# A change to a kernel

A Trainium2 kernel in raw Bass. Each change is traced through the code before it is run; then its result is given, and at the end why.

## The inputs

From the reference program:

~~~python
kernel_name = 'mk_gps_d1_gnn_r32_e59c22'
~~~

The reference program's inputs, by name, type and shape:

~~~text
x: float32 [50000, 256]
src: int32 [50000]
dst: int32 [50000]
edge_attr_64: float32 [50000, 64]
L0_gnn_W_edge: float32 [64, 64]
L0_gnn_W_n2m: float32 [128, 256]
L0_gnn_Wq: float32 [128, 128]
L0_gnn_bq: float32 [128]
L0_gnn_Wk: float32 [128, 128]
L0_gnn_bk: float32 [128]
L0_gnn_Wv: float32 [128, 128]
L0_gnn_bv: float32 [128]
L0_gnn_We: float32 [128, 64]
L0_gnn_Wskip: float32 [128, 128]
L0_gnn_bskip: float32 [128]
L0_gnn_Wbeta: float32 [1, 384]
L0_gnn_W_m2n: float32 [256, 128]
L0_mix_wq: float32 [256, 256]
L0_mix_bq: float32 [256]
L0_mix_wk: float32 [256, 256]
L0_mix_bk: float32 [256]
L0_mix_wv: float32 [256, 256]
L0_mix_bv: float32 [256]
L0_mix_wo: float32 [256, 256]
L0_mix_bo: float32 [256]
L0_ffn_weight: float32 [256, 256]
L0_ffn_bias: float32 [256]
~~~

## The kernel

This version passes the check below. Parts that the changes do not touch are left out, as marked.

~~~python
from contextlib import ExitStack
import concourse.bass as bass
from concourse import mybir
F32 = mybir.dt.float32
F32R = mybir.dt.float32r
BF16 = mybir.dt.bfloat16
I32 = mybir.dt.int32
ALU = mybir.AluOpType
ACT = mybir.ActivationFunctionType
AX_X = mybir.AxisListType.X
P = 128
N, D = 50000, 256
E, R = 50000, 64
C, H = 128, 4
HC = C // H
MH = 8
MC = D // MH
DC = D // P
T = 4
U = T * P
NU = -(-N // U)
LAST = N - U
DUP = (NU - 1) * U - LAST
EPS = 1e-5
# ... lines 25 to 34 stand in the diff
        self.i, self.k, self.total, self.cycle, self.apart = i, k, total, cycle, apart
        self.j = cycle * i + k
        self.s = k % 2
        self.static = isinstance(i, int)
    def slot(self, n):
        return self.k % n
    def back(self, n):
        k = (self.k - n) % self.cycle
        return Step(self.i + (self.k - n - k) // self.cycle, k, self.total, self.cycle, self.apart)
    def ahead(self, n):
        return self.back(-n)
    def wait_count(self, eng, semaphore, value):
        wait = eng.wait_ge(semaphore, value)
        if self.apart is not None:
# ... lines 49 to 53 left out
    def wait(self, eng, semaphore, per_step=1):
        self.wait_count(eng, semaphore, (self.j + 1) * per_step)
    def wait_free(self, eng, semaphore, per_step=1, slots=2):
        if not self.static or self.j >= slots:
            self.wait_count(eng, semaphore, (self.j - slots + 1) * per_step)
# ... lines 59 to 77 left out
def unit_rows(dram, st):
    if st.last():
        return dram[LAST:LAST + U, :]
    if st.static:
        return dram[st.j * U:(st.j + 1) * U, :]
    return dram[bass.ds(st.j * U, U), :]
# ... lines 84 to 87 left out
def half_rows(dram, st):
    u = half_unit(st)
    if st.static:
        first = LAST if u == NU - 1 else u * U
        rows = dram[first:first + U, :]
    else:
        rows = dram[bass.ds(u * U, U), :]
    return rows.rearrange("(p h t) d -> h p t d", h=2, t=2)[st.s]
class Split:
    def __init__(self, t, name, shape):
        self.high, self.low = t.sb(name + "_high", shape, F32R), t.sb(name + "_low", shape, F32R)
    def fill(self, nc, dve, frm, semaphore, done):
        nc.vector.tensor_copy(self.high[:], frm).then_inc(semaphore, 1)
        dve.wait_ge(semaphore, done + 1)
        nc.vector.tensor_tensor(self.low[:], frm, self.high[:], ALU.subtract).then_inc(semaphore, 1)
def split_matmul(nc, out, lhs, rhs, cols, row, start, stop):
    nc.tensor.matmul(out, lhs.low[cols], rhs.high[row], start=start, stop=False)
    nc.tensor.matmul(out, lhs.high[cols], rhs.low[row], start=False, stop=False)
    return nc.tensor.matmul(out, lhs.high[cols], rhs.high[row], start=False, stop=stop)
class Tools:
# ... lines 108 to 110 left out
    def sb(self, name, shape, dt=F32):
        return self.ctx.enter_context(self.nc.sbuf_tensor(name, shape, dt))
    def psum(self, name, shape, dt=F32):
        return self.ctx.enter_context(self.nc.psum_tensor(name, shape, dt))
    def sem(self, name):
        semaphore = self.ctx.enter_context(self.nc.semaphore(name))
        self.numbers.append(semaphore.num)
        return semaphore
    def clear(self):
        numbers = sorted(self.numbers)
        firsts = [n for n in numbers if n - 1 not in numbers]
        lasts = [n for n in numbers if n + 1 not in numbers]
        with self.nc.Block() as block:
            @block.gpsimd
            def _(pool):
                for first, last in zip(firsts, lasts):
                    pool.sem_clear(range(first, last + 1))
    def sems(self, *names):
# ... lines 129 to 139 stand in the diff
        t = Tools(nc, ctx)
        n2m_nat = t.sb("n2m_nat", [P, D])
        kvqs_nat = t.sb("kvqs_nat", [P, 4, P])
        we_nat = t.sb("we_nat", [P, R])
        wedge_nat = t.sb("wedge_nat", [R, 2, R])
        m2n_nat = t.sb("m2n_nat", [P, DC, P])
        ffn_nat = t.sb("ffn_nat", [P, DC, D])
        ffn_mean = t.sb("ffn_mean", [P, DC])
        ffn_less = t.sb("ffn_less", [P, DC])
        ffn_mid = t.sb("ffn_mid", [P, DC, D])
        weT = t.sb("weT", [R, C])
        skipT = t.sb("skipT_nat", [P, C])
        mixq, mixk = t.sb("mixq_nat", [P, DC, D]), t.sb("mixk_nat", [P, DC, D])
        b_k = t.sb("b_k", [P, D])
        b_rows = t.sb("b_rows", [P, 3, D])
        b_first = t.sb("b_first", [P, 3, D])
        b_second = t.sb("b_second", [P, 3, D])
        b_high = t.sb("b_high", [P, 3, D], F32R)
        b_round = t.sb("b_round", [P, 3, D], F32R)
        b_low = t.sb("b_low", [P, 3, D])
        two_rows = t.sb("two_rows", [P, 1])
        wbeta = t.sb("wbeta", [P, 3, C])
        src_i = t.sb("src_i", [NU, U], I32)
        dst_i = t.sb("dst_i", [NU, U], I32)
        prev_i = t.sb("prev_i", [NU, 1], I32)
        next_i = t.sb("next_i", [NU, 1], I32)
        src_f = t.sb("src_f", [NU, U])
# ... lines 167 to 173 stand in the diff
        psA = t.psum("setup_psA", [P, 512])
        psB = t.psum("setup_psB", [P, 512])
        psC = t.psum("setup_psC", [P, 512])
        psD = t.psum("setup_psD", [P, 512])
        psE = t.psum("setup_psE", [P, 512])
        psF = t.psum("setup_psF", [P, 512])
        psG = t.psum("setup_psG", [P, 512])
        psH = t.psum("setup_psH", [P, 512])
        weights_in, index_in, edges_filled, const_set, const_done = t.sems(
            "weights_in", "index_in", "edges_filled", "const_set", "const_done")
# ... lines 184 to 189 stand in the diff
        loads = [
            (n2m_nat[:], A["L0_gnn_W_n2m"]),
            (we_nat[:], A["L0_gnn_We"]),
            (wedge_nat[:, 0, :], A["L0_gnn_W_edge"]),
            (wedge_nat[:, 1, :], A["L0_gnn_W_edge"]),
            (m2n_nat[:], A["L0_gnn_W_m2n"].rearrange("(c p) m -> p c m", c=DC)),
            (ffn_nat[:], A["L0_ffn_weight"].rearrange("(c p) i -> p c i", c=DC)),
            (mixq[:], A["L0_mix_wq"].rearrange("(c p) o -> p c o", c=DC)),
            (mixk[:], A["L0_mix_wk"].rearrange("(c p) o -> p c o", c=DC)),
            (K.mixv[:], A["L0_mix_wv"].rearrange("(c p) o -> p c o", c=DC)),
            (K.mixo[:], A["L0_mix_wo"].rearrange("(c p) o -> p c o", c=DC)),
            (wbeta[:].rearrange("p a c -> p (a c)"), A["L0_gnn_Wbeta"].to_broadcast([P, 3 * C])),
        ]
        for n, w in enumerate(("Wk", "Wv", "Wq", "Wskip")):
# ... lines 204 to 212 left out
        src, dst = A["src"], A["dst"]
        index_loads = [
            (src_i[0:NU - 1, :], units(src)), (src_i[NU - 1:NU, :], row_of(src[LAST:N])),
            (dst_i[0:NU - 1, :], units(dst)), (dst_i[NU - 1:NU, :], row_of(dst[LAST:N])),
            (prev_i[1:NU - 1, :], dst[U - 1:(NU - 2) * U].rearrange("(u e) -> u e", e=1)[::U]),
            (prev_i[NU - 1:NU, :], row_of(dst[LAST - 1:LAST])),
            (next_i[0:NU - 1, :], dst[U:(NU - 1) * U + 1].rearrange("(u e) -> u e", e=1)[::U]),
        ]
        with nc.Block() as block:
            @block.sync
            def _(sp):
                sp.wait_ge(edges_filled, 2)
                for to, frm in index_loads:
# ... lines 226 to 233 stand in the diff
            def _(pool):
                nc.gpsimd.memset(K.edgeT[:], 0.0).then_inc(edge_zero, 1)
                nc.gpsimd.memset(prev_i[:], -1).then_inc(edges_filled, 1)
                nc.gpsimd.memset(next_i[:], -1).then_inc(edges_filled, 1)
                nc.gpsimd.memset(K.ident[:], 1.0).then_inc(const_set, 1)
                nc.gpsimd.memset(K.head_mask[:], 1.0).then_inc(const_set, 1)
                nc.gpsimd.memset(sel_w[:], 0.0).then_inc(const_set, 1)
                nc.gpsimd.memset(sel_m[:], 1.0).then_inc(const_set, 1)
                nc.gpsimd.memset(K.not_done[:], 1.0).then_inc(const_set, 1)
                nc.gpsimd.memset(K.last_unit[:], 1.0).then_inc(const_set, 1)
                nc.gpsimd.memset(K.neg_half[:], -0.5).then_inc(const_set, 1)
                nc.gpsimd.memset(K.minus_one[:], -1.0).then_inc(const_set, 1)
                pool.wait_ge(const_set, 8)
                nc.gpsimd.affine_select(out=K.ident[:], in_=K.ident[:], compare_op=ALU.is_equal, fill=0.0,
                                        base=0, pattern=[[-1, P]], channel_multiplier=1).then_inc(const_done, 1)
                mask = K.head_mask[:].rearrange("p (g e) -> p g e", e=MC)
                nc.gpsimd.affine_select(out=mask, in_=mask, compare_op=ALU.is_ge, fill=0.0, base=0,
                                        pattern=[[-MC, P // MC], [0, MC]],
                                        channel_multiplier=1).then_inc(const_set, 1)
                pool.wait_ge(const_set, 9)
                nc.gpsimd.affine_select(out=mask, in_=mask, compare_op=ALU.is_ge, fill=0.0, base=MC - 1,
                                        pattern=[[MC, P // MC], [0, MC]],
                                        channel_multiplier=-1).then_inc(const_done, 1)
                sel = sel_w[:].rearrange("h (g c) -> h g c", c=HC)
                for part in range(3):
                    nc.gpsimd.affine_select(out=sel, in_=sel, compare_op=ALU.not_equal, fill=1.0, base=-part * H,
                                            pattern=[[-1, H], [0, HC]], channel_multiplier=1).then_inc(sel_set, 1)
# ... lines 261 to 267 stand in the diff
                pool.wait_ge(edge_set, 1)
                nc.gpsimd.iota(K.pos_cols[:, NU - 1, T:2 * T], [[P, T]], base=LAST, channel_multiplier=1)
                nc.gpsimd.affine_select(out=K.not_done[:], in_=K.not_done[:], compare_op=ALU.is_ge, fill=0.0,
                                        base=-(DUP // T), pattern=[[0, 1]],
                                        channel_multiplier=1).then_inc(const_done, 1)
                for col, op in ((0, ALU.is_equal), (1, ALU.not_equal)):
                    nc.gpsimd.affine_select(out=K.last_unit[:, col:col + 1], in_=K.last_unit[:, col:col + 1],
                                            compare_op=op, fill=0.0, base=-(NU - 1), pattern=[[0, 1]],
# ... lines 276 to 281 stand in the diff
                nc.vector.tensor_copy(dst_f[:, 0:1], prev_i[:])
                nc.vector.tensor_copy(dst_f[:, U + 1:U + 2], next_i[:]).then_inc(dst_ready, 1)
                dve.wait_ge(dst_ready, 1)
                nc.vector.tensor_tensor(K.same[:], dst_f[:, 1:U + 2], dst_f[:, 0:U + 1],
                                        ALU.is_equal).then_inc(vec, 1)
                dve.wait_ge(vec, 1)
                nc.vector.tensor_scalar(K.pen[:], K.same[:], -1.0, BIG, ALU.add, ALU.mult).then_inc(vec, 1)
                nc.vector.tensor_scalar(keep[:], K.same[:, 1:U + 1], float(NOWHERE), None,
                                        ALU.mult).then_inc(vec, 1)
                dve.wait_ge(vec, 3)
                nc.vector.tensor_tensor(row_f[:], keep[:], dst_f[:, 1:U + 1], ALU.add).then_inc(rows_ready, 1)
                dve.wait_ge(cols_turned, 3)
                for cols, ps in ((K.src_cols[:], psE), (K.dst_cols[:], psF), (K.pos_cols[:, :, 0:T], psG)):
                    nc.vector.tensor_copy(cols.rearrange("p u t -> p t u"),
# ... lines 296 to 342 left out
            def _(pe):
# ... lines 344 to 361 left out
                pe.wait_ge(ffn_centred, 2 + DC)
                for i in range(DC):
                    for o in range(DC):
                        mm = nc.tensor.transpose(psC[:, i * D + o * P:i * D + (o + 1) * P],
                                                 ffn_mid[:, o, i * P:(i + 1) * P], K.ident[:])
                mm.then_inc(weights_turned, 1)
                pe.wait_ge(weT_ready, 1)
                pe.wait_ge(skip_nat, 1)
                for c in range(DC):
                    mm = nc.tensor.matmul(psD[:, P + c * C:P + (c + 1) * C], n2m_nat[:, c * P:(c + 1) * P], skipT[:],
                                          start=True, stop=True)
                mm.then_inc(skip_done, 1)
                nc.tensor.matmul(psH[:, 0:C], wedge_nat[:].rearrange("p a r -> p (a r)"), weT[:], start=True, stop=True
# ... lines 375 to 380 stand in the diff
                nc.scalar.copy(K.n2mT[:].rearrange("p c m -> p (c m)"), psB[:, 0:D]).then_inc(n2m_copied, 1)
                act.wait_ge(edgeT_ready, 1)
                act.wait_ge(edge_zero, 1)
                for half in range(2):
                    rows = slice(half * R, (half + 1) * R)
                    nc.scalar.copy(K.edgeT[rows, half, :], psH[rows, 0:C])
        t.clear()
def row_of(v):
    return v.rearrange("(a n) -> a n", a=1)
def project(nc, A, K):
    with ExitStack() as ctx:
        t = Tools(nc, ctx)
        xt = [t.sb(f"pj_x{s}", [P, T, D]) for s in range(4)]
        xn = [t.sb(f"pj_xn{s}", [P, T, D]) for s in range(2)]
        bn = [t.sb(f"pj_bn{s}", [P, T, 6]) for s in range(2)]
        mv = [t.sb(f"pj_mv{s}", [P, T, 2]) for s in range(2)]
        ve = [t.sb(f"pj_ve{s}", [P, T]) for s in range(2)]
        mr = [t.sb(f"pj_mr{s}", [P, T, 2]) for s in range(2)]
# ... lines 399 to 405 stand in the diff
        x_in, tabs_out = t.slots("pj_x_in", 4), t.slots("pj_tabs_out")
        pos_out, pos_done = K.project_pos_out, t.sem("pj_pos_done")
        bn_done, mv_done, ve_done, pow_done, mr_done, xn_done, stat_done = t.sems(
            "pj_bn_done", "pj_mv_done", "pj_ve_done", "pj_pow_done", "pj_mr_done", "pj_xn_done", "pj_stat_done")
        T_done, T_copied, m_done, m_high, m_low, p_done, p_added = t.sems(
            "pj_T_done", "pj_T_copied", "pj_m_done", "pj_m_high", "pj_m_low", "pj_p_done", "pj_p_added")
        def tiles(dram, st):
            return unit_rows(dram, st).rearrange("(p t) d -> p t d", t=T)
        def kv_of(st):
            return pr[st.s][:, 0:2 * T * C].rearrange("p (t d) -> p t d", t=T)
        def q_of(st):
            return pr[st.s][:, 2 * T * C:3 * T * C].rearrange("p (t d) -> p t d", t=T)
        with nc.Block() as block:
            @block.sync
            def _(sp):
                def load(st):
                    st.wait_free(sp, xn_done, T, slots=4)
                    sp.dma_start(xt[st.slot(4)][:], tiles(A["x"], st)).then_inc(x_in[st.slot(4)], 16)
                def body(st):
# ... lines 425 to 428 left out
                        load(st.ahead(2))
                    done = st.back(5)
                    if done.valid():
                        done.wait(sp, p_added, T)
                        if done.last():
                            done.back(1).wait_dma(sp, tabs_out, 2)
                        sp.dma_start(tiles(K.kv_tab, done), kv_of(done)).then_inc(tabs_out[done.s], 16)
                        sp.dma_start(tiles(K.q_tab, done), q_of(done)).then_inc(tabs_out[done.s], 16)
                sweep(sp, NU, 6, 5, body, cycle=4, reach=2)
                for s in range(2):
                    sp.wait_ge(tabs_out[s], 16 * 2 * (NU // 2))
            @block.vector
            def _(dve):
# ... lines 442 to 448 stand in the diff
                            nc.vector.bn_stats(bn[st.s][:, n, :], xt[st.slot(4)][:, n, :]).then_inc(bn_done, 1)
                        st.wait_free(dve, mr_done)
                        for n in range(T):
                            dve.wait_ge(bn_done, st.j * T + n + 1).then_inc(K.dve_waits, 1)
                            nc.vector.bn_aggr(mv[st.s][:, n, :], bn[st.s][:, n, :]).then_inc(mv_done, 1)
                    mid = st.back(3)
                    if mid.valid():
                        mid.wait(dve, m_high)
                        mid.wait_free(dve, p_done, T)
                        nc.vector.tensor_tensor(mT[mid.s].low[:], psM[mid.s][:], mT[mid.s].high[:], ALU.subtract
                                                ).then_inc(m_low, 1)
                    done = st.back(4)
                    if done.valid():
                        done.wait_dma_free(dve, tabs_out, 2)
                        for n in range(0, T, 2):
                            dve.wait_ge(p_done, done.j * T + n + 2)
                            for to, lo, hi in ((kv_of(done), 0, 2 * C), (q_of(done), 2 * C, 3 * C)):
                                nc.vector.tensor_tensor(
                                    to[:, n:n + 2, :], psP[:, n:n + 2, lo:hi],
                                    K.b_kvqs[:, lo:hi].rearrange("p (a d) -> p a d", a=1).to_broadcast([P, 2, hi - lo]),
                                    ALU.add).then_inc(p_added, 1)
                    if st.valid():
                        st.wait(dve, pow_done)
                        st.wait_free(dve, stat_done)
                        st.wait_free(dve, xn_done, T)
# ... lines 474 to 479 stand in the diff
                def body(st):
                    if st.valid():
                        st.wait(pool, mv_done, T)
                        nc.gpsimd.tensor_scalar(ve[st.s][:], mv[st.s][:, :, 1], EPS, None, ALU.add).then_inc(ve_done, 1)
                        st.wait_free(pool, mr_done)
                        st.wait_free(pool, stat_done)
                        st.wait_free(pool, xn_done, T)
                        st.wait(pool, ve_done)
                        nc.gpsimd.tensor_tensor(mr[st.s][:, :, 0], ve[st.s][:], K.neg_half[:], ALU.pow
                                                ).then_inc(pow_done, 1)
                    kept = st.back(1)
                    if kept.valid():
                        kept.wait(pool, mr_done)
                        nc.gpsimd.tensor_copy(K.stat_at(kept.j), mr[kept.s][:].rearrange("p t a -> p (t a)")
                                              ).then_inc(stat_done, 1)
                    if st.valid():
# ... lines 496 to 502 stand in the diff
            @block.tensor
            def _(pe):
                def body(st):
                    if st.valid():
                        st.wait(pe, xn_done, T)
                        if not (st.static and st.j == 0):
                            pe.wait_ge(T_copied, st.j * DC)
                        for c in range(DC):
                            for n in range(T):
                                mm = nc.tensor.transpose(psT[c][:, n * P:(n + 1) * P],
                                                         xn[st.s][:, n, c * P:(c + 1) * P], K.ident[:])
                        mm.then_inc(T_done, 1)
                    mid = st.back(1)
# ... lines 516 to 533 left out
            def _(act):
                def normalise(st, lo, hi):
                    if lo == 0:
# ... lines 537 to 539 left out
                    for n in range(lo, hi):
# ... lines 541 to 563 left out
def attend(nc, A, K):
    with ExitStack() as ctx:
# ... lines 566 to 582 left out
        idx = [t.sb(f"at_idx{s}", [P, 2, T], I32) for s in range(6)]
# ... lines 584 to 592 left out
        skip_added = t.sem("at_skip_added")
# ... lines 594 to 599 left out
        def edge_tiles(dram, st):
            return unit_rows(dram, st).rearrange("(p t) d -> p t d", t=T)
        with nc.Block() as block:
            @block.sync
            def _(sp):
# ... lines 605 to 610 left out
                def body(st):
# ... lines 612 to 628 left out
                    if late.valid():
                        late.wait(sp, scT_copied)
                        rows = H * T
                        to = (K.score_tab[late.j * rows:(late.j + 1) * rows, :] if late.static else
                              K.score_tab[bass.ds(late.j * rows, rows), :])
# ... lines 634 to 640 left out
            def _(pool):
# ... lines 642 to 645 left out
                def gather(st):
                    st.wait(pool, idx_done)
                    st.wait_free(pool, kj_done, slots=6)
                    for n in range(T):
                        nc.gpsimd.indirect_dma_start(
                            out=kv[st.slot(6)][:, n, :], out_offset=None, in_=K.kv_tab[:, :],
                            in_offset=bass.IndirectOffsetOnAxis(ap=idx[st.slot(6)][:, 0, n:n + 1], axis=0),
                            ).then_inc(kv_in[st.slot(6)], 16)
                    st.wait_free(pool, prod_done, slots=6)
                    for n in range(T):
                        nc.gpsimd.indirect_dma_start(
                            out=qd[st.slot(6)][:, n, :], out_offset=None, in_=K.q_tab[:, :],
                            in_offset=bass.IndirectOffsetOnAxis(ap=idx[st.slot(6)][:, 1, n:n + 1], axis=0),
# ... lines 659 to 664 left out
            def _(dve):
                def index(st):
                    st.wait_dma_free(dve, kv_in, T)
                    st.wait_dma_free(dve, qd_in, T)
                    nc.vector.tensor_copy(idx[st.slot(6)][:, 0, :], K.cols_at(K.src_cols, st.j))
                    nc.vector.tensor_copy(idx[st.slot(6)][:, 1, :], K.cols_at(K.dst_cols, st.j)).then_inc(idx_done, 1)
# ... lines 671 to 1025 left out
                for d in range(DC):
                    ins = nc.vector.tensor_tensor(kvm[:, d, :], kvm[:, d, :], K.head_mask[:], ALU.mult)
                ins.then_inc(kvm_ready, 1)
                dve.wait_ge(ks_turned, 1)
                nc.vector.tensor_copy(K.ksum[:], psS[:].rearrange("p c d -> p (c d)"))
                dve.wait_ge(g_done, 1)
                K.G.fill(nc, dve, psG[:], vec, 1)
        t.clear()
def aggregate(nc, A, K):
    with ExitStack() as ctx:
        t = Tools(nc, ctx)
        vj = [t.sb(f"ag_vj{s}", [P, T, C]) for s in range(4)]
        wg = [t.sb(f"ag_wg{s}", [P, U], BF16) for s in range(4)]
        vT = [t.sb(f"ag_vT{s}", [P, U]) for s in range(2)]
# ... lines 1040 to 1046 stand in the diff
        psR = [t.psum(f"ag_psR{s}", [P, T, C]) for s in range(2)]
        vj_in, wg_in, rows_out = t.slots("ag_vj_in", 4), t.slots("ag_wg_in", 4), t.slots("ag_rows_out", 4)
        v_turned, v_copied, w_spread, msg_done, run_done, run_turned, rows_done, pos_done = t.sems(
            "ag_v_turned", "ag_v_copied", "ag_w_spread", "ag_msg_done", "ag_run_done", "ag_run_turned",
            "ag_rows_done", "ag_pos_done")
        pos_out, wg_zero = K.aggregate_pos_out, t.sem("ag_wg_zero")
        with nc.Block() as block:
            @block.sync
            def _(sp):
                sp.wait_ge(wg_zero, 4)
                def load(st):
                    st.wait_free(sp, v_turned, slots=4)
                    sp.dma_start(vj[st.slot(4)][:], unit_rows(K.vj_tab, st).rearrange("(p t) d -> p t d", t=T)
                                 ).then_inc(vj_in[st.slot(4)], 16)
                    st.wait_free(sp, w_spread, slots=4)
                    frm = (K.wgt_tab[st.j * WR:(st.j + 1) * WR, :] if st.static else
                           K.wgt_tab[bass.ds(st.j * WR, WR), :])
# ... lines 1064 to 1105 left out
            def _(act):
                def body(st):
                    if st.valid():
                        st.wait(act, v_turned)
                        st.wait_free(act, msg_done)
                        nc.scalar.copy(vT[st.s][:].rearrange("c (p t) -> c t p", t=T),
                                       psV[st.s][:].rearrange("c (t p) -> c t p", t=T)).then_inc(v_copied, 1)
                    late = st.back(3)
                    if late.valid():
                        late.wait(act, run_turned)
                        late.wait_dma_free(act, rows_out)
                        nc.scalar.copy(rows[late.slot(4)][:], psR[late.s][:]).then_inc(rows_done, 1)
                sweep(act, NU, 4, 3, body, cycle=4)
            @block.vector
# ... lines 1120 to 1126 stand in the diff
                        position(st.ahead(1))
                    if st.ahead(2).valid():
                        position(st.ahead(2))
                    mid = st.back(1)
                    if mid.valid():
                        mid.wait(dve, msg_done)
                        mid.wait_free(dve, run_turned, slots=4)
                        if mid.static and mid.j == 0:
                            first = 0.0
                        else:
                            dve.wait_ge(run_done, mid.j)
                            col = U - DUP if mid.last() else U
                            first = run[mid.back(1).slot(4)][:, col - 1:col]
                        nc.vector.tensor_tensor_scan(run[mid.slot(4)][:], psG[mid.s][:], msg[mid.s][:], first,
                                                     ALU.mult, ALU.add).then_inc(run_done, 1)
                    if st.valid():
                        st.wait(dve, v_copied)
# ... lines 1144 to 1149 stand in the diff
                for s in range(4):
                    nc.gpsimd.memset(wg[s][:], 0.0).then_inc(wg_zero, 1)
                def body(st):
# ... lines 1153 to 1159 stand in the diff
        t.clear()
def combine(nc, A, K):
    HT = 2
    with ExitStack() as ctx:
        t = Tools(nc, ctx)
        def two(name, shape, dt=F32):
            return [t.sb(f"cb_{name}{s}", shape, dt) for s in range(2)]
        def two_split(name, shape):
            return [Split(t, f"cb_{name}{s}", shape) for s in range(2)]
        xt = [t.sb(f"cb_x{s}", [P, HT, D]) for s in range(8)]
        ax = [t.sb(f"cb_ax{s}", [P, HT, 2, C]) for s in range(8)]
        mr, xn = two("mr", [P, HT * 2]), two("xn", [P, HT, D])
        xnT, qnT, xmT = [two_split(n, [P, DC, HT * P]) for n in ("xnT", "qnT", "xmT")]
        qnF = two("qnF", [P, DC, HT * P])
        ex, pk, qn = two("ex", [P, HT, D]), two("pk", [P, HT, D]), two("qn", [P, HT, D])
        nrm, rn = two("nrm", [P, HT, MH]), two("rn", [P, HT, MH])
        gp, gs, ge, beta = two("gp", [P, HT, 2 * C]), two("gs", [P, HT]), two("ge", [P, HT]), two("beta", [P, HT])
        dif, o = two("dif", [P, HT, C]), two("o", [P, HT, C])
        oT = two_split("oT", [P, HT * P])
        x1 = [t.sb(f"cb_x1{s}", [P, HT, D]) for s in range(4)]
        bn, mv, ve = two("bn", [P, HT, 6]), two("mv", [P, HT, 2]), two("ve", [P, HT])
        rs, xm, y = two("rs", [P, HT]), two("xm", [P, HT, D]), two("y", [P, HT, D])
        psT = t.psum("cb_psT", [P, DC, HT * P])
        psQ = [t.psum(f"cb_psQ{s}", [P, HT, D]) for s in range(2)]
        psN = t.psum("cb_psN", [P, DC, HT * P])
        psO = t.psum("cb_psO", [P, HT * P])
# ... lines 1186 to 1192 stand in the diff
                 "xm M Mh Ml Y y").split()
        S = {n: t.sem("cb_" + n) for n in names}
        with nc.Block() as block:
            @block.sync
            def _(sp):
                def load(st):
                    slot = st.slot(8)
                    st.wait_free(sp, S["x1"], slots=8)
                    sp.dma_start(xt[slot][:], half_rows(A["x"], st)).then_inc(x_in[slot], 16)
                    st.wait_free(sp, S["gs"], HT, slots=8)
                    st.wait_free(sp, S["o"], slots=8)
                    sp.dma_start(ax[slot][:, :, 1, :], half_rows(K.skip_tab, st)).then_inc(skip_in[slot], 16)
                    if st.s == 0:
# ... lines 1206 to 1212 stand in the diff
                        load(st.ahead(1))
                    if st.ahead(2).valid():
                        load(st.ahead(2))
                    done = st.back(8)
                    if done.valid():
                        done.wait(sp, S["y"])
                        if done.static and half_unit(done) == NU - 1:
                            done.back(1).wait_dma(sp, y_out)
                            done.back(2).wait_dma(sp, y_out)
                        sp.dma_start(half_rows(K.out, done), y[done.s][:]).then_inc(y_out[done.s], 16)
                sweep(sp, 2 * NU, 16, 8, body, cycle=8, apart=K.sp_waits)
                for s in range(2):
                    sp.wait_ge(y_out[s], 16 * NU)
            @block.gpsimd
            def _(pool):
                def gather(st):
                    unit_of(st).wait_dma(pool, edge_in)
                    for n in range(HT):
# ... lines 1231 to 1237 stand in the diff
                    if st.static and st.j == 0:
                        gather(st)
                    if st.ahead(1).valid():
                        st.ahead(1).wait_free(pool, S["gs"], HT, slots=8)
                        gather(st.ahead(1))
                    if d.valid():
                        d.wait(pool, S["ve"])
                        d.wait_free(pool, S["xm"], HT)
                        nc.gpsimd.tensor_tensor(rs[d.s][:], ve[d.s][:], K.neg_half[:, 0:HT], ALU.pow
                                                ).then_inc(S["rs"], 1)
                    if b.valid():
                        b.wait(pool, S["Nh"])
                        b.wait_free(pool, S["F"])
                        nc.gpsimd.tensor_tensor(qnT[b.s].low[:], qnF[b.s][:], qnT[b.s].high[:], ALU.subtract
# ... lines 1252 to 1266 left out
            def _(dve):
# ... lines 1268 to 1278 left out
                def body(st):
# ... lines 1280 to 1344 left out
                    if a.valid():
                        a.wait(dve, S["rn"])
                        a.wait_free(dve, S["N"])
# ... lines 1348 to 1358 left out
            def _(pe):
# ... lines 1360 to 1370 left out
                def body(st):
# ... lines 1372 to 1392 left out
                    if b.valid():
# ... lines 1394 to 1396 left out
                        turn(psN, qn[b.s], b).then_inc(S["N"], 1)
# ... lines 1398 to 1431 left out
            def _(act):
# ... lines 1433 to 1442 left out
                def body(st):
# ... lines 1444 to 1463 left out
                    if b.valid():
                        b.wait(act, S["N"])
# ... lines 1466 to 1485 left out
                            nc.scalar.activation(dif[c.s][:, n, :], dif[c.s][:, n, :], ACT.Copy,
                                                 scale=beta[c.s][:, n:n + 1]).then_inc(S["db"], 1)
                sweep(act, 2 * NU, 8, 6, body, cycle=8)
class Kept:
    def __init__(self, nc, ctx, out):
        t = Tools(nc, ctx)
        self.out = out
        self.pool_waits, self.dve_waits, self.pe_waits, self.sp_waits = t.sems(
            "pool_waits", "dve_waits", "pe_waits", "sp_waits")
        self.project_pos_out, self.aggregate_pos_out = t.slots("pj_pos_out", 4), t.slots("ag_pos_out", 4)
        self.kv_in, self.qd_in, self.agg_in = t.slots("at_kv_in", 6), t.slots("at_qd_in", 6), t.slots("cb_agg_in", 8)
        def dram(name, shape, dt=F32):
            return nc.dram_tensor(name, shape, dt).ap()
# ... lines 1499 to 1505 stand in the diff
        self.minus_one = t.sb("minus_one", [P, 1])
        self.head_mask = t.sb("head_mask", [P, P])
        self.sel_w = t.sb("sel_w", [P, C], BF16)
        self.sel_m = t.sb("sel_m", [P, C], BF16)
        self.not_done = t.sb("not_done", [P, 1])
        self.last_unit = t.sb("last_unit", [P, 2])
        self.mixv, self.mixo = [t.sb(n, [P, DC, D]) for n in ("mixv", "mixo")]
        self.mixq, self.mixks = Split(t, "mixq", [P, DC, D]), Split(t, "mixks", [P, DC, D + C])
        self.b_kvqs = t.sb("b_kvqs", [P, 4 * C])
        self.b_k1, self.b_v = [t.sb(n, [P, D]) for n in ("b_k1", "b_v")]
        self.b_parts = t.sb("b_parts", [P, 3, D], F32R)
        self.ones2 = t.sb("ones2", [P, P], F32R)
        self.kvqT = Split(t, "kvqT", [P, 3 * C])
# ... lines 1519 to 1523 left out
        self.src_cols, self.dst_cols = [t.sb(n, [P, NU, T], I32) for n in ("src_cols", "dst_cols")]
        self.pos_cols = t.sb("pos_cols", [P, NU, 2 * T], I32)
        self.same = t.sb("same", [NU, U + 1])
        self.pen = t.sb("pen", [NU, U + 1])
        self.stat = t.sb("stat", [P, NU, T * 2])
        self.M = t.sb("M", [P, DC, D + 1])
        self.G = Split(t, "G", [P, DC, D])
        self.ksum = t.sb("ksum", [P, D])
    def stat_at(self, j):
        if isinstance(j, int):
            return self.stat[:, j, :]
        return self.stat[:, bass.ds(j, 1), :].rearrange("p a b -> p (a b)")
    def stat_half(self, st):
        half = slice(st.s * T, (st.s + 1) * T)
# ... lines 1538 to 1547 stand in the diff
        K = Kept(nc, ctx, out)
        for stage in STAGES:
            stage(nc, A, K)
def kernel(**inputs):
    import numpy as _np
    import concourse.bacc as _bacc
    from concourse import mybir as _mybir
    from concourse.bass_utils import run_bass_kernel_spmd as _run
    nc = _bacc.Bacc("TRN2", target_bir_lowering=False, num_devices=1)
    arrays, args = {}, {}
    for name, a in inputs.items():
        a = _np.ascontiguousarray(a)
        arrays[f"in_{name}_dram"] = a
        args[name] = nc.dram_tensor(f"in_{name}_dram", a.shape, _mybir.dt.from_np(a.dtype), kind="ExternalInput").ap()
    out = nc.dram_tensor("out_0_dram", (N, D), F32, kind="ExternalOutput").ap()
# ... lines 1563 to 1565 left out
~~~

## The check

Each version is built for the chip and then run in the instruction-level simulator with its race detector on. The run must end, and the outputs must be finite and agree with the reference within bounds. A version can fail by a data race, a semaphore race, a deadlock, NaN or inf, wrong values, a read of memory that it has not written, or a refusal by the build. The simulator fills memory that was never written with NaN and refuses most reads of bytes that still belong to an earlier tile.

## Change 1, to the kernel above

~~~diff
--- before.py
+++ after.py
@@ -25,10 +25,10 @@
 BIG = 1e30
 SCALE = float(HC) ** -0.5
 WR = 3 * H + 1
-POS_ROWS = 125
+LINE = 16
 EARLY = 3
 NOWHERE = 1 << 20
-assert N % POS_ROWS == 0
+assert N * LINE % P == 0
 assert N == E and C == P and NU <= P and DUP % T == 0
 class Step:
     def __init__(self, i, k, total, cycle=2, apart=None):
@@ -129,11 +129,11 @@
         return [self.sem(n) for n in names]
     def slots(self, name, n=2):
         return [self.sem(f"{name}{s}") for s in range(n)]
-def scatter_positions(nc, K, pos, tiles, semaphore):
+def scatter_positions(nc, K, pos, number, tiles, semaphore):
     for n in tiles:
         nc.gpsimd.indirect_dma_start(
             out=K.pos_tab[:, :], out_offset=bass.IndirectOffsetOnAxis(ap=pos[:, n:n + 1], axis=0),
-            in_=pos[:, T + n:T + n + 1], in_offset=None, bounds_check=N - 1, oob_is_err=False,
+            in_=number[:, n, :], in_offset=None, bounds_check=N - 1, oob_is_err=False,
             ).then_inc(semaphore, 16)
 def setup(nc, A, K):
     with ExitStack() as ctx:
@@ -167,7 +167,7 @@
         dst_f = t.sb("dst_f", [NU, U + 2])
         row_f = t.sb("row_f", [NU, U])
         keep = t.sb("keep", [NU, U])
-        no_edge = t.sb("no_edge", [POS_ROWS, N // POS_ROWS], I32)
+        no_edge = t.sb("no_edge", [P, N * LINE // P], I32)
         zero_row = t.sb("zero_row", [1, C])
         sel_w = t.sb("sel_w_f", [P, C])
         sel_m = t.sb("sel_m_f", [P, C])
@@ -184,6 +184,7 @@
         weights_turned, weT_ready, edgeT_ready, cols_turned, rows_turned = t.sems(
             "weights_turned", "weT_ready", "edgeT_ready", "cols_turned", "rows_turned")
         vec, dst_ready, rows_ready, parts = t.sems("setup_vec", "dst_ready", "rows_ready", "bias_parts")
+        no_edge_set = t.sem("no_edge_set")
         skip_nat, skip_done, edge_zero = t.sems("skip_turned", "skip_done", "edge_zero")
         sel_set, split, fills_set, edge_set, fills_out, n2m_copied, ffn_centred = t.sems(
             "sel_set", "weights_split", "fills_set", "edge_set", "fills_out", "n2m_copied", "ffn_centred")
@@ -226,8 +227,7 @@
                     sp.dma_start(to, frm, allow_slow_non_contiguous=True).then_inc(index_in, 16)
                 for to, frm in loads:
                     sp.dma_start(to, frm).then_inc(weights_in, 16)
-                sp.wait_ge(fills_set, 2)
-                sp.dma_start(K.pos_tab.rearrange("(p a) c -> p (a c)", p=POS_ROWS), no_edge[:]).then_inc(fills_out, 16)
+                sp.wait_ge(fills_set, 1)
                 sp.dma_start(K.run_tab[E:E + 1, :], zero_row[:]).then_inc(fills_out, 16)
                 sp.wait_ge(fills_out, 32)
             @block.gpsimd
@@ -261,7 +261,6 @@
                     pool.wait_ge(sel_set, part + 1)
                 nc.gpsimd.affine_select(out=sel_m[:], in_=sel_m[:], compare_op=ALU.is_equal, fill=0.0,
                                         base=-3 * H, pattern=[[0, C]], channel_multiplier=1).then_inc(sel_set, 1)
-                nc.gpsimd.memset(no_edge[:], E).then_inc(fills_set, 1)
                 nc.gpsimd.memset(zero_row[:], 0.0).then_inc(fills_set, 1)
                 nc.gpsimd.iota(K.pos_cols[:, :, T:2 * T], [[U, NU], [P, T]], base=0, channel_multiplier=1
                                ).then_inc(edge_set, 1)
@@ -276,6 +275,7 @@
                                             channel_multiplier=1).then_inc(const_done, 1)
             @block.vector
             def _(dve):
+                nc.vector.memset(no_edge[:], E).then_inc(no_edge_set, 1)
                 dve.wait_ge(index_in, 16 * len(index_loads))
                 nc.vector.tensor_copy(src_f[:], src_i[:])
                 nc.vector.tensor_copy(dst_f[:, 1:U + 1], dst_i[:])
@@ -375,6 +375,8 @@
                                  ).then_inc(edgeT_ready, 1)
             @block.scalar
             def _(act):
+                act.wait_ge(no_edge_set, 1)
+                act.dma_start(K.pos_tab.rearrange("n c -> (n c)").rearrange("(p a) -> p a", p=P), no_edge[:]).then_inc(fills_out, 16)
                 act.wait_ge(weights_turned, 1)
                 nc.scalar.copy(weT[:], psD[0:R, 0:C]).then_inc(weT_ready, 1)
                 act.wait_ge(weights_turned, 4)
@@ -399,7 +401,9 @@
         xnT = [t.sb(f"pj_xnT{s}", [P, DC, U]) for s in range(2)]
         mT = [Split(t, f"pj_mT{s}", [P, U]) for s in range(2)]
         pr = [t.sb(f"pj_pr{s}", [P, 3 * T * C]) for s in range(2)]
-        pos = [t.sb(f"pj_pos{s}", [P, 2 * T], I32) for s in range(4)]
+        pos = [t.sb(f"pj_pos{s}", [P, T], I32) for s in range(4)]
+        number = [t.sb(f"pj_number{s}", [P, T, LINE], I32) for s in range(4)]
+        number_clear = t.sem("pj_number_clear")
         psT = [t.psum(f"pj_psT{c}", [P, U]) for c in range(DC)]
         psM = [t.psum(f"pj_psM{s}", [P, U]) for s in range(2)]
         psP = t.psum("pj_psP", [P, T, 4 * C])
@@ -442,7 +446,9 @@
                 def body(st):
                     if st.valid():
                         st.wait_dma_free(dve, pos_out, EARLY)
-                        nc.vector.tensor_copy(pos[st.slot(4)][:], K.cols_at(K.pos_cols, st.j)).then_inc(pos_done, 1)
+                        nc.vector.tensor_copy(pos[st.slot(4)][:], K.cols_at(K.pos_cols, st.j, 0, T))
+                        nc.vector.tensor_copy(number[st.slot(4)][:, :, 0], K.cols_at(K.pos_cols, st.j, T, 2 * T)
+                                              ).then_inc(pos_done, 1)
                         st.wait_dma(dve, x_in)
                         st.wait_free(dve, mv_done, T)
                         for n in range(T):
@@ -474,6 +480,9 @@
                         nc.vector.scalar_tensor_tensor(out=mr[st.s][:, :, 1], in0=mv[st.s][:, :, 0], scalar=-1.0,
                                                        in1=mr[st.s][:, :, 0], op0=ALU.mult, op1=ALU.mult
                                                        ).then_inc(mr_done, 1)
+                for s in range(4):
+                    nc.vector.memset(number[s][:], 0).then_inc(number_clear, 1)
+                dve.wait_ge(number_clear, 4)
                 sweep(dve, NU, 6, 4, body, cycle=4)
             @block.gpsimd
             def _(pool):
@@ -496,7 +505,7 @@
                         st.wait(pool, pos_done)
                         if st.last():
                             st.back(1).wait_dma(pool, pos_out, EARLY)
-                        scatter_positions(nc, K, pos[st.slot(4)], range(EARLY), pos_out[st.slot(4)])
+                        scatter_positions(nc, K, pos[st.slot(4)], number[st.slot(4)], range(EARLY), pos_out[st.slot(4)])
                 sweep(pool, NU, 2, 1, body, cycle=4, apart=K.pool_waits)
                 for s in range(4):
                     pool.wait_ge(pos_out[s], 16 * EARLY * len(range(s, NU, 4)))
@@ -1040,7 +1049,9 @@
         msg = [t.sb(f"ag_msg{s}", [P, U]) for s in range(2)]
         run = [t.sb(f"ag_run{s}", [P, U]) for s in range(4)]
         rows = [t.sb(f"ag_rows{s}", [P, T, C]) for s in range(4)]
-        pos = [t.sb(f"ag_pos{s}", [P, 2 * T], I32) for s in range(4)]
+        pos = [t.sb(f"ag_pos{s}", [P, T], I32) for s in range(4)]
+        number = [t.sb(f"ag_number{s}", [P, T, LINE], I32) for s in range(4)]
+        number_clear = t.sem("ag_number_clear")
         psV = [t.psum(f"ag_psV{s}", [P, U]) for s in range(2)]
         psW = [t.psum(f"ag_psW{s}", [P, U]) for s in range(2)]
         psG = [t.psum(f"ag_psG{s}", [P, U]) for s in range(2)]
@@ -1120,7 +1131,9 @@
             def _(dve):
                 def position(st):
                     st.wait_dma_free(dve, pos_out, T - EARLY)
-                    nc.vector.tensor_copy(pos[st.slot(4)][:], K.cols_at(K.pos_cols, st.j)).then_inc(pos_done, 1)
+                    nc.vector.tensor_copy(pos[st.slot(4)][:], K.cols_at(K.pos_cols, st.j, 0, T))
+                    nc.vector.tensor_copy(number[st.slot(4)][:, :, 0], K.cols_at(K.pos_cols, st.j, T, 2 * T)
+                                          ).then_inc(pos_done, 1)
                 def body(st):
                     if st.static and st.j == 0:
                         position(st)
@@ -1144,6 +1157,9 @@
                         st.wait(dve, w_spread)
                         st.wait_free(dve, run_done)
                         nc.vector.tensor_tensor(msg[st.s][:], vT[st.s][:], psW[st.s][:], ALU.mult).then_inc(msg_done, 1)
+                for s in range(4):
+                    nc.vector.memset(number[s][:], 0).then_inc(number_clear, 1)
+                dve.wait_ge(number_clear, 4)
                 sweep(dve, NU, 4, 1, body, cycle=4)
             @block.gpsimd
             def _(pool):
@@ -1153,7 +1169,7 @@
                     st.wait(pool, pos_done)
                     if st.last():
                         st.back(1).wait_dma(pool, pos_out, T - EARLY)
-                    scatter_positions(nc, K, pos[st.slot(4)], range(EARLY, T), pos_out[st.slot(4)])
+                    scatter_positions(nc, K, pos[st.slot(4)], number[st.slot(4)], range(EARLY, T), pos_out[st.slot(4)])
                 sweep(pool, NU, 2, 0, body, cycle=4, apart=K.pool_waits)
                 for s in range(4):
                     pool.wait_ge(pos_out[s], 16 * (T - EARLY) * len(range(s, NU, 4)))
@@ -1186,7 +1202,7 @@
         psF = t.psum("cb_psF", [P, HT, D])
         psM = t.psum("cb_psM", [P, DC, HT * P])
         psY = t.psum("cb_psY", [P, HT, D])
-        last_edge = [t.sb(f"cb_last_edge{s}", [P, T], I32) for s in range(4)]
+        last_edge = [t.sb(f"cb_last_edge{s}", [P, T, LINE], I32) for s in range(4)]
         x_in, skip_in, agg_in = t.slots("cb_x_in", 8), t.slots("cb_skip_in", 8), K.agg_in
         edge_in, y_out = t.slots("cb_edge_in", 4), t.slots("cb_y_out")
         names = ("mr xn T Th Tl q ex phi pk nrm nre rn qn N Nc Nh Nl gs ge gb beta dif db o O Oh Ol F x1 bn mv ve rs "
@@ -1206,7 +1222,7 @@
                         for half in (0, 1):
                             st.ahead(half).wait_dma_free(sp, agg_in, HT)
                         sp.dma_start(last_edge[slot // 2][:], unit_rows(K.pos_tab, unit_of(st)).rearrange(
-                            "(p t) c -> p (t c)", t=T)).then_inc(edge_in[slot // 2], 16)
+                            "(p t) c -> p t c", t=T)).then_inc(edge_in[slot // 2], 16)
                 def body(st):
                     if st.static and st.j == 0:
                         load(st)
@@ -1231,7 +1247,7 @@
                         col = st.s * HT + n
                         nc.gpsimd.indirect_dma_start(
                             out=ax[st.slot(8)][:, n, 0, :], out_offset=None, in_=K.run_tab[:, :],
-                            in_offset=bass.IndirectOffsetOnAxis(ap=last_edge[st.slot(8) // 2][:, col:col + 1], axis=0),
+                            in_offset=bass.IndirectOffsetOnAxis(ap=last_edge[st.slot(8) // 2][:, col, 0:1], axis=0),
                             ).then_inc(agg_in[st.slot(8)], 16)
                 def body(st):
                     a, b, d = st.back(2), st.back(3), st.back(5)
@@ -1499,7 +1515,7 @@
         self.kv_tab, self.q_tab, self.skip_tab = dram("kv_tab", (N, 2 * C)), dram("q_tab", (N, C)), dram("skip_tab", (N, C))
         self.vj_tab = dram("vj_tab", (E, C))
         self.run_tab = dram("run_tab", (E + 1, C))
-        self.pos_tab = dram("pos_tab", (N, 1), I32)
+        self.pos_tab = dram("pos_tab", (N, LINE), I32)
         self.score_tab, self.wgt_tab = dram("score_tab", (NU * H * T, P)), dram("wgt_tab", (NU * WR, U), BF16)
         self.ident = t.sb("ident", [P, P])
         self.neg_half = t.sb("neg_half", [P, T])
@@ -1538,10 +1554,10 @@
         if st.static:
             return self.stat[:, half_unit(st), half]
         return self.stat[:, bass.ds(half_unit(st), 1), half].rearrange("p a b -> p (a b)")
-    def cols_at(self, cols, j):
+    def cols_at(self, cols, j, lo=0, hi=None):
         if isinstance(j, int):
-            return cols[:, j, :]
-        return cols[:, bass.ds(j, 1), :].rearrange("p a b -> p (a b)")
+            return cols[:, j, lo:hi]
+        return cols[:, bass.ds(j, 1), lo:hi].rearrange("p a b -> p (a b)")
 STAGES = [setup, project, attend, softmax, readout, aggregate, combine]
 def build(nc, A, out):
     with ExitStack() as ctx:
~~~

### Trace

1. The diff, hunk by hunk.
- POS_ROWS goes, LINE = 16 comes, with an assert on N * LINE.
- `scatter_positions` takes `number` and reads `number[:, n, :]`.
- `no_edge` becomes [128, N*16/128] I32; semaphore `no_edge_set` is added.
- SP drops the `pos_tab` fill and waits `fills_set` >= 1.
- The Pool memset of `no_edge` goes; a Vector memset with `no_edge_set` replaces it.
- The Scalar queue waits `no_edge_set`, then issues the fill DMA on `fills_out`.
- project and aggregate: `pos` shrinks to [P, T], `number` [P, T, 16] in 4 slots and `number_clear` are added, with two copies per step, four memsets before the sweep, and new scatter arguments.
- combine: `last_edge` is [P, T, 16], its load pattern is "p t c", and the gather offset is `[:, col, 0:1]`.
- `pos_tab` is (N, 16); `cols_at` takes lo and hi.

2. Fill shape. N * LINE = 800000, and 800000 / 128 = 6250, so the assert holds. `K.pos_tab.rearrange("n c -> (n c)")` is 800000 contiguous elements, and the second rearrange gives [128, 6250], equal to `no_edge`. Each partition row is 25000 bytes. Every one of the 50000 rows gets E in all 16 columns. E = 50000 is below 2^24, so the Vector memset into int32 is exact. Shapes and value agree.

3. Setup space. `no_edge` grows from 1600 to 25000 bytes per partition. The printed setup tensors sum roughly as: naturals, mixes and small weights 14 KB, b_k 1 KB, the six bias tensors 18.4 KB, wbeta 1.5 KB, index tensors about 12.3 KB, `no_edge` 25 KB, the rest 1.5 KB, so about 74 KB. The printed tensors of `Kept` come to about 47 KB, with a few weight tensors left out. Even with 15 KB for those, the sum is near 136 KB against the roughly 208 KiB usable that the Trainium skill's SBUF page gives. Tens of KB remain.

4. Order of the fill. Does the DMA read `no_edge` before the memset lands? `nc.vector.memset(no_edge[:], E).then_inc(no_edge_set, 1)` is answered by `act.wait_ge(no_edge_set, 1)` on the queue that issues the DMA. The memset is the first Vector instruction and waits on nothing, so Scalar cannot be stuck there, and its later copies that release others are only delayed. No cycle.

5. `fills_set` now has one increment, from `zero_row`, and SP waits for 1. With the old wait of 2 it would hang; the diff changed it. `fills_out` gets 16 from SP and 16 from Scalar. Can another mix meet `sp.wait_ge(fills_out, 32)` early? The total of all increments is 32, so the wait means both DMAs ended in full. The DMA page of the Trainium skill warns about partial counts of two DMAs sharing one semaphore; no intermediate value is waited for here. The setup block therefore ends after both landed, and `t.clear()` comes after the block, so `no_edge` is not reused under a running DMA and the clear of `fills_out` meets no late increment. The fill also precedes every scatter in project.

6. `number` bytes. Before the sweep, four memsets increment `number_clear` to 4 and `dve.wait_ge(number_clear, 4)` follows, so the copies into column 0 come after the zeros. Columns 1 to 15 are zero for the whole stage. No other engine writes `number`. Both in project and in aggregate the buffers are separate allocations under their own names, each with its own memsets.

7. Trips in project. j = 0: slot 0, `wait_dma_free` passes, `pos[0]` gets columns 0..3 of `pos_cols` and `number[0][:, :, 0]` gets 4..7; `pos_done` = 1. Pool waits `pos_done` >= 1 and scatters tiles 0..2. j = 4: slot 0 again; the wait on `pos_out[0]` covers step 0's three scatters, which read both `pos[0]` and `number[0]`, so the one semaphore protects both buffers. Last, j = 97: slot 1, after step 93. The helper's body is among the left-out lines, but its arguments are unchanged and the new buffer has the same readers as the old.

8. Only the second copy carries the increment. Is the first one finished when Pool sees it? Both run on Vector, whose queue the skill calls strict FIFO, with a flush after each operation, and the attend stage's `index` uses the same shape for an indirect DMA's offsets. The copies touch different tiles, so there is no read-after-write between them. The first is complete when the second signals.

9. `cols_at`. Static: `cols[:, j, 0:4]` is [P, 4], matching `pos`; `cols[:, j, 4:8]` matches `number[:, :, 0]`, stride 16. Dynamic: [P, 1, 4] merged to [P, 4]; does merging a strided size-1 dim fail? `stat_half` merges a half-row slice of `stat` in exactly this form with stride 8 and count 4, and size 1 makes the outer stride irrelevant. For `src_cols`, lo=0 and hi=None still yield all T columns, so `index` in attend is unaffected.

10. Scatter. Each index names a row of `pos_tab`, now 16 wide, and the source is [P, 16]. Rows repeated by equal neighbours carry NOWHERE (1048576) and exceed bounds N-1, so they are dropped as before. Row r covers elements 16r to 16r+15, hence distinct rows do not overlap. The last unit's DUP overlap still waits on `st.back(1)`. Aggregate does tile 3 in the same way, with wait count T - EARLY = 1.

11. combine. A unit is 512 rows; "(p t) c -> p t c" gives [128, 4, 16], the shape of `last_edge`. All bytes read were filled in setup or scattered. For half 1, n = 1, col = 3, and `[:, 3, 0:1]` is [P, 1]: row p*4+3, column 0, the edge number or E, the zero row of `run_tab`. Reuse of `last_edge` still waits on `agg_in` for both halves of the former unit. Growth is 768 bytes, with combine's printed tensors at about 107 KB plus `Kept`; room is ample.

12. Weighing. No fault has been found. The riskiest new access is the Scalar-queue fill of `pos_tab` from a Vector-written buffer, closed by `act.wait_ge(no_edge_set, 1)` before it and `sp.wait_ge(fills_out, 32)` after it. Next is the reuse of `number`, closed by `st.wait_dma_free(dve, pos_out, EARLY)`. The forecast is a pass, with slight doubt about the left-out helpers.

Verdict before the run: it passes the check (chance of passing: 88 in 100).

### Result

The version passed the check. It also gave the right result on a Trainium2 chip.

## Why change 1 passed

A near version failed with a semaphore race:

~~~text
SemaphoreRace: Activation (I-232) waits for semaphore $151 fills_set >= 1, which can be met by DVE (I-127) (incremented it to 1) and also by Pool (I-118) (incremented it to 2): on hardware the wait may pass after either.
~~~

From that version to this one:

~~~diff
--- before.py
+++ after.py
@@ -26,9 +26,8 @@
 SCALE = float(HC) ** -0.5
 WR = 3 * H + 1
-POS_ROWS = 125
 LINE = 16
 EARLY = 3
 NOWHERE = 1 << 20
-assert N % POS_ROWS == 0
+assert N * LINE % P == 0
 assert N == E and C == P and NU <= P and DUP % T == 0
 class Step:
@@ -169,5 +168,5 @@
         row_f = t.sb("row_f", [NU, U])
         keep = t.sb("keep", [NU, U])
-        no_edge = t.sb("no_edge", [POS_ROWS, N // POS_ROWS * LINE], I32)
+        no_edge = t.sb("no_edge", [P, N * LINE // P], I32)
         zero_row = t.sb("zero_row", [1, C])
         sel_w = t.sb("sel_w_f", [P, C])
@@ -186,4 +185,5 @@
             "weights_turned", "weT_ready", "edgeT_ready", "cols_turned", "rows_turned")
         vec, dst_ready, rows_ready, parts = t.sems("setup_vec", "dst_ready", "rows_ready", "bias_parts")
+        no_edge_set = t.sem("no_edge_set")
         skip_nat, skip_done, edge_zero = t.sems("skip_turned", "skip_done", "edge_zero")
         sel_set, split, fills_set, edge_set, fills_out, n2m_copied, ffn_centred = t.sems(
@@ -228,5 +228,5 @@
                 for to, frm in loads:
                     sp.dma_start(to, frm).then_inc(weights_in, 16)
-                sp.wait_ge(fills_set, 2)
+                sp.wait_ge(fills_set, 1)
                 sp.dma_start(K.run_tab[E:E + 1, :], zero_row[:]).then_inc(fills_out, 16)
                 sp.wait_ge(fills_out, 32)
@@ -276,5 +276,5 @@
             @block.vector
             def _(dve):
-                nc.vector.memset(no_edge[:], E).then_inc(fills_set, 1)
+                nc.vector.memset(no_edge[:], E).then_inc(no_edge_set, 1)
                 dve.wait_ge(index_in, 16 * len(index_loads))
                 nc.vector.tensor_copy(src_f[:], src_i[:])
@@ -376,6 +376,6 @@
             @block.scalar
             def _(act):
-                act.wait_ge(fills_set, 1)
-                act.dma_start(K.pos_tab.rearrange("(p a) c -> p (a c)", p=POS_ROWS), no_edge[:]).then_inc(fills_out, 16)
+                act.wait_ge(no_edge_set, 1)
+                act.dma_start(K.pos_tab.rearrange("n c -> (n c)").rearrange("(p a) -> p a", p=P), no_edge[:]).then_inc(fills_out, 16)
                 act.wait_ge(weights_turned, 1)
                 nc.scalar.copy(weT[:], psD[0:R, 0:C]).then_inc(weT_ready, 1)
~~~

The weakest place is the start of the `pos_tab` fill. `no_edge` is now written by Vector, and the fill DMA is issued from the Scalar queue. It is kept right by `nc.vector.memset(no_edge[:], E).then_inc(no_edge_set, 1)` paired with `act.wait_ge(no_edge_set, 1)`. That semaphore has a single increment in the printed lines, so reaching 1 names the writer.

The near version put this memset on `fills_set`, which the Pool memset of `zero_row` also increments, and Scalar waited `fills_set` >= 1. The message says the wait can be met by DVE (I-127) or by Pool (I-118). If Pool comes first, the DMA could send out `no_edge` before the memset has finished. That wrong data is not run; the run shows only the race report. SP's wait of 2 there needed both increments and was sound.

The rule comes from the message: a wait must not be satisfiable by alternative increments that nothing orders. Here each of the two semaphores has one producer, and `sp.wait_ge(fills_set, 1)` names the `zero_row` memset. `fills_out` is still shared by two DMAs, but its wait asks for 32, the full total, before the block ends. The other changed bounds, from `POS_ROWS` to `P`, only reshape the fill.

The trace in hindsight. The forecast was right. Steps 4 and 5 decided it: `no_edge_set` guards the fill, and the waits on `fills_set` and `fills_out` each need their full totals. Step 11 is false at "Growth is 768 bytes": four slots go from 16 to 256 bytes, which is 960. Step 10 is false at "carry NOWHERE (1048576)": `row_f` is `keep` plus `dst`, so the value is 1048576 plus the node number, still out of bounds. Step 7 rests on the left-out `wait_dma_free`. Step 8 leans on the flush, which the Trainium skill's VectorE page says is no data-visibility fence. The result settles the doubts about helpers and space for this run; the chip's right output does not prove step 8's ordering.

To carry over. When a memset moves to another engine and its consumer to another queue, list every increment of the semaphore waited on. If a wait below the total can be met by either of two unordered producers, it does not prove that the needed one is done.
